# A change to a kernel

A Trainium2 kernel in raw Bass. Each change is traced through the code before it is run; then its result is given, and at the end why.

## The inputs

From the reference program:

~~~python
kernel_name = 'mk_macaron_d1_jaxref_r4_28c420'
~~~

The reference program's inputs, by name, type and shape:

~~~text
L0_attn_x: float32 [1, 4096, 256]
L0_attn_Wk: float32 [256, 256]
L0_attn_Wq: float32 [256, 256]
L0_attn_Wv: float32 [256, 256]
L0_attn_Wo: float32 [256, 256]
L0_attn_bo: float32 [256]
L0_attn_kln_g: float32 [16]
L0_attn_kln_b: float32 [16]
L0_attn_qln_g: float32 [16]
L0_attn_qln_b: float32 [16]
L0_ffn_base_W: float32 [256, 256]
L0_ffn_base_b: float32 [256]
L0_ffn_shared_A: float32 [16, 256]
L0_ffn_shared_B: float32 [256, 16]
L0_ffn_routed_A: float32 [6, 16, 256]
L0_ffn_routed_B: float32 [6, 256, 16]
L0_ffn_router_W: float32 [6, 256]
L0_ffn_router_b: float32 [6]
~~~

## The kernel

This version passes the check below. Parts that the changes do not touch are left out, as marked.

~~~python
import concourse.bass as bass
from concourse import mybir
from contextlib import ExitStack
import math
F32 = mybir.dt.float32
F16 = mybir.dt.float16
BF16 = mybir.dt.bfloat16
I32 = mybir.dt.int32
ALU = mybir.AluOpType
ACTF = mybir.ActivationFunctionType
AX = mybir.AxisListType
T, D = 4096, 256
P = 128
NT = T // P
NH, HS = 16, 16
NE, R = 6, 16
NR = (NE + 1) * R
NA = NR + NE
EPS = 1e-5
CH = 512
NC = T // CH
TC = CH // P
GH = 4
# ... lines 24 to 33 left out
RING = 5
XS = 4
ACC, SIDE = 6, 7
START_BANKS = (7, 5, 4, 3)
NW = 7
# ... lines 39 to 61 left out
UNITS, BATCHES = attention_units()
# ... lines 63 to 83 left out
def prepare(c):
    for k in range(3):
        yield 1.7, "moments1", (c, k)
    for a in range(2):
        yield 0.8, "scale1", (c, a)
# ... lines 89 to 94 stand in the diff
        if n > tiles[0]:
            yield 0.7, "squares", n - 1
        yield 0.3, "square", n
    yield 1.8, "value", (c, 0)
# ... lines 99 to 107 left out
    for stage in ("turnout", "projout"):
# ... lines 109 to 112 left out
def spread(items, first, last):
    items = list(items)
    total = sum(w for w, _, _ in items)
    at, steps = 0.0, {}
    for w, stage, n in items:
        steps.setdefault(first + int(at / total * max(last - first, 1)), []).append((stage, n))
# ... lines 119 to 133 stand in the diff
        for s in steps:
            yield from s.get(k, [])
def schedule():
    yield from startup()
    for stage, n in together(prepare(0), front(0, 0, 1)):
# ... lines 139 to 183 left out
        for stage, n in side[u]:
# ... lines 185 to 195 left out
    for _, stage, n in tail(NC - 1):
        yield stage, n
ORDER = list(schedule())
def general_order(c):
    if c == 0:
        yield from startup()
    else:
        for _, stage, n in front(0, 0, c):
# ... lines 204 to 211 stand in the diff
    if stage == "turnin0":
        return n <= 3
    if stage in ("turn1", "value"):
# ... lines 215 to 219 left out
    def up(self):
        self.n += 1
        return self.sem, 1
    def at(self):
        return self.sem, self.n
class Pass:
    def __init__(self, name, semaphore, order, banks, scalar, x, x_in):
        def s(q):
            return semaphore(f"{name}_{q}")
# ... lines 229 to 235 stand in the diff
        self.sq_ok, self.ss_ok, self.norm_ok, self.high_ok, self.low_ok = (s(q) for q in ("sq_ok", "ss_ok", "norm_ok", "high_ok", "low_ok"))
# ... lines 237 to 250 stand in the diff
def heads(t_):
    return t_.rearrange("p (h c) -> p h c", c=HS)
def build(nc, ap, out, always_general=False):
    ctx = ExitStack()
    with ctx:
        def sb(name, shape, dt=F32):
            return ctx.enter_context(nc.sbuf_tensor(name, shape, dt))
        def semaphore(name):
# ... lines 259 to 264 stand in the diff
        vf = sb("vf", [P, NT, NH, VL])
        ring = sb("ring", [P, RING * 2 * CH])
# ... lines 267 to 273 stand in the diff
        mx = ring[:, GEN0 + 2 * NH:GEN0 + 3 * NH]
        mh = ring[:, GEN0 + 3 * NH:GEN0 + 4 * NH].bitcast(F16)
# ... lines 276 to 285 stand in the diff
        oT = sb("oT", [P, CH])
        att = sb("att", [P, TC, D])
        ones = oT[0:2, 0:CH // 2].bitcast(F16)
        zeros = att[0:2 * NH, :, :].rearrange("p n d -> p (n d)").bitcast(F16)
        ident = sb("ident", [P, P])
        identh = sb("identh", [P, P], F16)
        idents = (ident, identh)
# ... lines 293 to 305 stand in the diff
        gain_rows = sb("gain_rows", [1, 4, HS])
        absg = sb("absg", [P, 4])
        size = sb("size", [P, 2])
        expo = sb("expo", [P, 2], I32)
# ... lines 310 to 316 left out
        lg, ex, fr, fp, rank = ([sb(f"{q}{f}", [P, TC, NE]) for f in range(2)] for q in ("lg", "ex", "fr", "fp", "rank"))
# ... lines 318 to 321 left out
        ss = sb("ss", [P, TC, 2 * NH])
# ... lines 323 to 325 left out
        ps = ctx.enter_context(nc.psum_tensor("ps", [P, 8 * CH], F32))
        def bank(b, n=1):
            return ps[:, b * CH:(b + n) * CH]
# ... lines 329 to 336 stand in the diff
            "gen_in", "gen_mm", "gen_max", "gen_tr", "gen_copy", "gen_out"))
        s_ok, exp_ok, mask_ok, pv, acc_read, bo_ok = (semaphore(q) for q in ("s_ok", "exp_ok", "mask_ok", "pv", "acc_read", "bo_ok"))
        def x_main(c):
            return x_all[:, c % XS, :, :]
        main = Pass("m", semaphore, ORDER, START_BANKS, on_scalar, x_main, lambda c: (x_in[c], 16))
        gen = Pass("g", semaphore, [q for c in range(NC) for q in general_order(c)], (SIDE,), lambda *_: False, lambda c: xg,
# ... lines 343 to 349 stand in the diff
        block = ctx.enter_context(nc.Block())
# ... lines 351 to 357 stand in the diff
            if n >= 1:
                e.wait_ge(K.ss_ok, n)
            if n >= TC and n % TC == 0:
                e.wait_ge(K.high_ok, n)
                e.wait_ge(K.low_ok, n)
            e.wait_ge(*K.done["qk", n])
            e.tensor_tensor(sq[:, :], qn[:, n % TC, :], qn[:, n % TC, :], ALU.mult).then_inc(K.sq_ok, 1)
        def low(e, K, c, b):
            k = TC * c + BLOCKS.index(b)
            e.wait_ge(K.high_ok, k + 1)
            e.tensor_tensor(split[:, 1, b, :], qT[k % 2][:, :], split[:, 0, b, :], ALU.subtract).then_inc(K.low_ok, 1)
        def weight_blocks(k):
# ... lines 370 to 392 stand in the diff
            n0 = c * TC + 2 * a
            return vf[:, n0:n0 + 2, :, 0:HS], bank(b).rearrange("p (n h c) -> p n h c", n=2, c=HS)
        @block.sync
        def _(sp):
            def load_x(c):
                sp.dma_start(x_main(c), x_v[:, c * TC:(c + 1) * TC, :]).then_inc(x_in[c], 16)
            def write_parts(K, c, b):
                k, t = TC * c + BLOCKS.index(b), slice(c * CH, (c + 1) * CH)
                sp.wait_ge(K.low_ok, k + 1)
                sp.dma_start(parts_d[:, b // 2, b % 2 * P:(b % 2 + 1) * P, t].rearrange("s p t -> p s t"), split[:, :, b, :]).then_inc(K.parts_out[b], 16)
                if b >= 2:
                    sp.wait_ge(K.parts_out[b], 16 * (c + 1))
                    rows = parts_d[:, 1, b % 2 * P:(b % 2 + 1) * P, t].rearrange("s (p e d) t -> s e d p t", p=4, e=2)
# ... lines 406 to 408 left out
            def fetch(K, c, g):
# ... lines 410 to 413 left out
                rows = parts_d[:, 0, g * GH * HS:(g + 1) * GH * HS, t].rearrange("s (p e d) t -> s e d p t", p=2, e=2)
                shifts = shift_d[:, g * GH:(g + 1) * GH, t].rearrange("s (p e) t -> e s p t", e=2)
                for e in range(2):
                    for i, s in enumerate(PARTS[0]):
                        sp.dma_start(queries[HR * e + HS * i:HR * e + HS * (i + 1), 2 * g:2 * g + 2, :], rows[s, e]).then_inc(K.q_in[g], 16)
                    sp.dma_start(queries[HR * e + SH:HR * e + SH + 2, 2 * g:2 * g + 2, :], shifts[e]).then_inc(K.q_in[g], 16)
            half = lambda w: w.rearrange("(b p) e -> p b e", p=P)
            load_x(0)
            sp.dma_start(raw_a[0:R, :], ap["shared_A"]).then_inc(W_IN[0], 16)
            sp.dma_start(raw_a[R:NR, :], ap["routed_A"].rearrange("e r d -> (e r) d")).then_inc(W_IN[0], 16)
# ... lines 424 to 436 stand in the diff
                sp.dma_start(keys[HR * e + SH:HR * e + SH + 2, :, :].rearrange("r p (k t) -> r (p k) t", t=CH),
# ... lines 438 to 443 stand in the diff
            value = sp.value_load(flag[0:1, 0:1], min_val=0, max_val=1)
            with sp.If(value == 0):
                sp.wait_ge(shift_in, 32)
                sp.wait_ge(ones_in, 32)
                for c in range(NC):
                    if c >= 1:
                        sp.wait_ge(gen_max, GEN_AT[TC * c])
# ... lines 451 to 480 left out
        def _(pool):
            def select(o, k, pattern, cm, op, fill):
                pool.memset(o, 0.0).then_inc(const, 1)
                pool.wait_ge(const, 2 * k + 1)
                pool.affine_select(out=o, in_=o, compare_op=op, fill=fill, base=0, pattern=pattern,
                                   channel_multiplier=cm).then_inc(const, 1)
            select(ident[:, :], 0, [[-1, P]], 1, ALU.not_equal, 1.0)
            select(identh[:, :], 1, [[-1, P]], 1, ALU.not_equal, 1.0)
# ... lines 489 to 494 stand in the diff
            pool.memset(att[:, :, :], 0.0).then_inc(const, 1)
            pool.memset(vf[:, :, :, HS:HS + 1], 1.0).then_inc(const, 1)
            for stage, n in ORDER:
# ... lines 498 to 509 left out
                elif stage == "mask":
                    tiles = probs[:, n % RING, :].rearrange("p (k t) -> p k t", t=P)
                    pool.wait_ge(exp_ok, n + 1)
                    for part in UNITS[n][3]:
                        m = pool.affine_select(out=tiles[:, part, :], in_=tiles[:, part, :], compare_op=ALU.is_ge, fill=0.0, base=0,
                                               pattern=[[0, len(range(8)[part])], [1, P]], channel_multiplier=-1)
                    m.then_inc(mask_ok, 1)
        @block.scalar
        def _(act):
            half = lambda w: w.rearrange("(b p) r -> p b r", p=P)
            for i, name in enumerate(["qln_g", "qln_b", "kln_g", "kln_b"]):
                act.dma_start(gain_rows[:, i, :], ap[name].rearrange("(a n) -> a n", a=1)).then_inc(rows_in, 16)
# ... lines 522 to 538 stand in the diff
                        act.wait_ge(pv, BATCH_OF[u - RING] + 1)
                    act.wait_ge(s_ok, u + 1)
                    act.activation(probs[:, u % RING, :], bank(2 * (u % SLOTS), 2), ACTF.Exp, bias=0.0, scale=1.0).then_inc(exp_ok, 1)
        @block.vector
        def _(dve):
            def rsqrt_seed(own, y, v, z):
                dve.wait_ge(*own.at())
                dve.tensor_scalar(z.bitcast(I32), v.bitcast(I32), 1, None, ALU.logical_shift_right).then_inc(*own.up())
# ... lines 547 to 576 left out
            def scale(K, ln, c, a):
# ... lines 578 to 582 left out
            def move(K, stage, n):
                dst, src = moved(stage, n, K.bank[stage, n])
                if stage == "value":
# ... lines 586 to 598 stand in the diff
                per_tile = lambda i: r[:, i, :].unsqueeze(2).broadcast_to([P, TC, NE])
                other = e_.unsqueeze(2).broadcast_to([P, TC, NE, NE])
                each = e_.unsqueeze(3).broadcast_to([P, TC, NE, NE])
                coef = [LN2 ** i / math.factorial(i) for i in range(10)]
                dve.wait_ge(*own.at())
                if k == 0:
                    dve.tensor_reduce(r[:, 0, :].unsqueeze(2), l, AX.X, ALU.max).then_inc(*own.up())
                    dve.wait_ge(*own.at())
                    dve.tensor_tensor(l, l, per_tile(0), ALU.subtract).then_inc(*own.up())
# ... lines 608 to 641 left out
                else:
                    dve.tensor_reduce(r[:, 2, :].unsqueeze(2), rank_, AX.X, ALU.add).then_inc(*own.up())
                    dve.wait_ge(*own.at())
                    dve.scalar_tensor_tensor(out=r[:, 3, :], in0=r[:, 1, :], scalar=1e-6, in1=r[:, 2, :], op0=ALU.mult, op1=ALU.add).then_inc(*own.up())
                    dve.wait_ge(*own.at())
                    dve.reciprocal(r[:, 3, :], r[:, 3, :]).then_inc(*own.up())
                    if c >= 1:
                        dve.wait_ge(K.hw_ok[f], 2 * c)
                    dve.wait_ge(*own.at())
                    dve.tensor_tensor(wt[f][:, :, 1:NE + 1], rank_, per_tile(3), ALU.mult).then_inc(K.wt_ok[f], 1)
# ... lines 652 to 670 stand in the diff
            def roots(K, c, k):
# ... lines 672 to 678 stand in the diff
            def norm(K, n):
                q = heads(qn[:, n % TC, :])
                dve.wait_ge(K.sq_ok, n + 1)
                dve.wait_ge(*K.own.at())
                dve.tensor_tensor(q, q, inv[:, n % TC, :].unsqueeze(2).broadcast_to([P, 2 * NH, HS]), ALU.mult).then_inc(K.norm_ok, 1)
            def turn_heads(K, c, b):
# ... lines 685 to 690 left out
                dve.wait_ge(K.ready, K.use["heads", (c, b)])
                g = 2 * (b // 2)
                dve.tensor_scalar(q, bank(K.bank["heads", (c, b)]), scaled[:, g:g + 1], scaled[:, g + 1:g + 2], ALU.mult, ALU.add).then_inc(K.read, 1)
                if c >= 1:
                    dve.wait_ge(K.parts_out[b], 16 * c)
# ... lines 696 to 710 stand in the diff
                    inner(K, int(stage[-1]), n)
                elif stage in ("route0", "route1"):
                    route(K, int(stage[-1]), *n)
                elif stage in ("outer0", "outer1"):
# ... lines 715 to 720 left out
                    norm(K, n)
                elif stage == "heads":
# ... lines 723 to 729 stand in the diff
                                         op0=ALU.mult, op1=ALU.add).then_inc(*own.up())
                dve.wait_ge(*own.at())
                dve.tensor_scalar(size[:, :], size[:, :], 1e-18, 1e18, ALU.max, ALU.min).then_inc(*own.up())
                dve.wait_ge(*own.at())
                dve.tensor_scalar(expo[:, :], size[:, :].bitcast(I32), 23, None, ALU.logical_shift_right).then_inc(*own.up())
# ... lines 735 to 737 left out
                dve.tensor_tensor(size[:, 0:1], size[:, 1:2], size[:, 0:1], ALU.subtract).then_inc(*own.up())
                dve.wait_ge(*own.at())
                dve.tensor_scalar(expo[:, 0:1], size[:, 0:1], 0.5, 127.0, ALU.mult, ALU.add).then_inc(*own.up())
                dve.wait_ge(*own.at())
                dve.tensor_scalar(expo[:, 1:2], expo[:, 0:1], -1.0, 254.0, ALU.mult, ALU.add).then_inc(*own.up())
                dve.wait_ge(*own.at())
                dve.tensor_scalar(size[:, :].bitcast(I32), expo[:, :], 23, None, ALU.logical_shift_left).then_inc(*own.up())
                dve.wait_ge(*own.at())
                for i in range(4):
                    dve.scalar_tensor_tensor(out=scaled[:, i:i + 1], in0=gains[:, i:i + 1], scalar=SCALE, in1=size[:, i // 2:i // 2 + 1],
# ... lines 748 to 753 stand in the diff
            dve.tensor_tensor(gain_rows[:, :, :], gain_rows[:, :, :], gain_rows[:, :, :], ALU.mult).then_inc(*own.up())
            dve.wait_ge(*own.at())
            dve.tensor_reduce(bound[:, 4:8].unsqueeze(2), gain_rows[:, :, :], AX.X, ALU.add).then_inc(*own.up())
            bv = bound[:, :].rearrange("p (k b c) -> p k b c", k=4, c=2)
            dve.wait_ge(bnd_root, 1)
            dve.scalar_tensor_tensor(out=bound[:, 12:14], in0=bv[:, 0, :, 0], scalar=float(HS) ** 0.5, in1=bv[:, 2, :, 1],
                                     op0=ALU.mult, op1=ALU.add).then_inc(*own.up())
            dve.wait_ge(*own.at())
            dve.tensor_tensor(bound[:, 14:15], bound[:, 12:13], bound[:, 13:14], ALU.mult).then_inc(*own.up())
            dve.wait_ge(*own.at())
            dve.tensor_scalar(bound[:, 15:16], bound[:, 14:15], SCALE * SCALE, -1.0 if always_general else SAFE, ALU.mult, ALU.is_le).then_inc(*own.up())
            dve.wait_ge(*own.at())
            dve.tensor_copy(flag[:, :], bound[:, 15:16]).then_inc(*own.up())
            dve.memset(bank(ACC), 0.0).then_inc(zeroed, 1)
            dve.wait_ge(*own.at())
            value = dve.value_load(flag[0:1, 0:1], min_val=0, max_val=1)
            with dve.If(value == 0):
# ... lines 771 to 779 stand in the diff
                        if stage == "weigh0":
                            weigh(dve, gen, 0, n)
                        elif stage == "heads":
                            low(dve, gen, *n)
                    for n in range(TC * c, TC * (c + 1)):
                        dve.wait_ge(*gen.own.at())
                        for i, (h, k, j0) in enumerate(GEN[n]):
                            dve.wait_ge(gen_mm, GEN_AT[n] + i + 1)
                            dve.tensor_reduce(mx2[:, h, k:k + 1], bank(0, 4)[:, 0:min(4 * CH, (n + 1) * P - j0)], AX.X, ALU.max).then_inc(gen_max, 1)
# ... lines 789 to 809 left out
            for stage, n in ORDER:
# ... lines 811 to 817 left out
                elif stage == "divide":
                    g = n % NG
                    tiles = bank(main.bank["divide", n]).rearrange("p (n q c) -> p n q c", n=TC, q=GH)
                    dve.wait_ge(main.ready, main.use["divide", n])
                    dve.reciprocal(den[:, :, :], tiles[:, :, :, HS]).then_inc(*main.own.up())
                    dve.wait_ge(*main.own.at())
                    dve.tensor_tensor(att[:, :, g * GH * HS:(g + 1) * GH * HS].rearrange("p n (q c) -> p n q c", q=GH), tiles[:, :, :, 0:HS],
                                      den[:, :, :].unsqueeze(3).broadcast_to([P, TC, GH, HS]), ALU.mult).then_inc(main.read, 1)
                elif stage == "projout":
                    c, a = n
# ... lines 828 to 834 stand in the diff
                return pe.matmul(o, lhsT, rhs, start=start, stop=stop, skip_group_check=True)
            def side_bank(K, key):
# ... lines 837 to 849 stand in the diff
                b = side_bank(K, key)
                pe.wait_ge(const, NCONST)
# ... lines 852 to 855 left out
                m.then_inc(K.ready, 1)
            def inner(K, f, c):
                key = (f"inner{f}", c)
                b = side_bank(K, key)
                pe.wait_ge(K.w_ok, 1)
                for a in range(2):
# ... lines 862 to 868 stand in the diff
                b = side_bank(K, key)
                pe.wait_ge(K.hw_ok[f], 2 * (c + 1))
                for i in range(TC):
                    m = pe.transpose(b[0:NR + 1, i * P:(i + 1) * P], h4[f][:, i, :], ident[:, :])
                m.then_inc(K.ready, 1)
            def outer(K, f, c, a):
# ... lines 875 to 897 stand in the diff
                pe.wait_ge(K.w_ok, 6)
                for i in range(2):
# ... lines 900 to 906 stand in the diff
                pe.wait_ge(K.norm_ok, TC * (c + 1))
                for i in range(TC):
                    m = pe.transpose(o[:, i * P:(i + 1) * P], qn[:, i, b * P:(b + 1) * P], ident[:, :])
                m.then_inc(K.ready, 1)
# ... lines 911 to 916 stand in the diff
                    turn(K, 1, *n)
                elif stage == "inner0":
# ... lines 919 to 961 left out
            def scores(u):
                c, g, blocks, _ = UNITS[u]
# ... lines 964 to 979 left out
            def values(b):
                c, g, units, masked, first, last = BATCHES[b]
# ... lines 982 to 992 left out
                blocks = sorted([(q0, h % GH, h, j, w, u, bk, col) for u in units for h, j, q0, w, bk, col in UNITS[u][2]])
# ... lines 994 to 998 left out
            for stage, n in ORDER:
# ... lines 1000 to 1010 left out
                elif stage == "turnout":
                    c, a = n
                    b = side_bank(main, (stage, n))
                    pe.wait_ge(*main.done["divide", NG * c + NG - 1])
# ... lines 1015 to 1017 left out
                    m.then_inc(main.ready, 1)
                elif stage == "projout":
                    c, a = n
                    b = side_bank(main, (stage, n))
# ... lines 1022 to 1029 stand in the diff
                elif stage == "inner1":
                    inner(main, 1, n)
                elif stage == "turnin1":
# ... lines 1033 to 1056 left out
~~~

## The check

Each version is built for the chip and then run in the instruction-level simulator with its race detector on. The run must end, and the outputs must be finite and agree with the reference within bounds. A version can fail by a data race, a semaphore race, a deadlock, NaN or inf, wrong values, a read of memory that it has not written, or a refusal by the build. The simulator fills memory that was never written with NaN and refuses most reads of bytes that still belong to an earlier tile.

## Change 1, to the kernel above

~~~diff
--- before.py
+++ after.py
@@ -89,6 +89,8 @@
     for a in range(2):
         yield 1.5, "turn1", (c, a)
     yield 0, "addbo", c
+    if c == 0:
+        yield 0, "balance", 0
     tiles = range(TC * c, TC * (c + 1))
     for n in tiles:
         yield 1.8, "qk", n
@@ -119,15 +121,11 @@
         at += w
     return steps
 def startup():
-    yield "weight", 0
-    yield "balance", 0
-    after = {("turn0", (0, 0)): [1, 2], ("inner0", 0): [3, 4], ("route0", (0, 2)): [5, 6]}
+    after = {("scale0", (0, 1)): [("sizes", 0)], ("turn0", (0, 1)): [("weight", 0)], ("route0", (0, 5)): [("weight", 1), ("weight", 2)],
+             ("turnin0", 0): [("sizes", 1)], ("outer0", (0, 1)): [("weight", 3), ("weight", 4), ("weight", 5), ("weight", 6)]}
     for _, stage, n in front(0, 0, 0):
         yield stage, n
-        for k in after.get((stage, n), []):
-            yield "weight", k
-        if (stage, n) == ("turnin0", 0):
-            yield "centre", 0
+        yield from after.get((stage, n), [])
 def together(*lists):
     steps = [spread(items, 0, 400) for items in lists]
     for k in range(401):
@@ -204,8 +202,9 @@
             yield stage, n
     for _, stage, n in prepare(c):
         yield stage, n
-BANK_STAGES = ("turn0", "turn1", "turn2", "inner0", "inner1", "turnin0", "turnin1", "outer0", "outer1", "qk", "value", "heads",
+BANK_STAGES = ("sizes", "turn0", "turn1", "turn2", "inner0", "inner1", "turnin0", "turnin1", "outer0", "outer1", "qk", "value", "heads",
                "divide", "turnout", "projout")
+SPLIT_STAGES = ("turn0", "turn1", "turn2", "turnin0", "turnin1", "turnout")
 def on_scalar(stage, n):
     if stage == "turn0":
         return n[0] <= 3
@@ -229,7 +228,8 @@
         self.x, self.x_in = x, x_in
         self.ready, self.read, self.read_act = s("ready"), s("read"), s("read_act")
         self.own = Step(s("own"))
-        self.w_turned, self.w_ok, self.centred = s("w_turned"), s("w_ok"), s("centred")
+        self.w_turned, self.w_high, self.w_ok, self.sid_ok = s("w_turned"), s("w_high"), s("w_ok"), s("sid_ok")
+        self.high_act = s("high_act")
         self.xn_ok = [s(f"xn_ok{i}") for i in range(3)]
         self.wt_ok = [s(f"wt_ok{i}") for i in range(2)]
         self.hw_ok = [s(f"hw_ok{i}") for i in range(2)]
@@ -237,14 +237,17 @@
         self.parts_out = [s(f"parts_out{b}") for b in range(4)]
         self.k_in = [[s(f"k_in{c}_{i}") for i in range(2)] for c in range(NC)]
         self.q_in = [s(f"q_in{g}") for g in range(NG)]
-        self.use, self.bank, self.done, self.last, self.scalar = {}, {}, {}, {}, scalar
+        self.use, self.bank, self.done, self.last, self.scalar, self.high = {}, {}, {}, {}, scalar, {}
         held, count, rotate = {}, {self.read: 0, self.read_act: 0}, True
         for stage, n in order:
             rotate = rotate and stage != "scores"
             if stage in BANK_STAGES:
                 i = len(self.use)
                 b = banks[i % len(banks)] if rotate else SIDE
-                reader = self.read_act if scalar(stage, n) else self.read
+                parts = stage in SPLIT_STAGES
+                if parts and scalar(stage, n):
+                    self.high[stage, n] = (self.high_act, len(self.high) + 1)
+                reader = self.read_act if scalar(stage, n) and not parts else self.read
                 count[reader] += 1
                 self.use[stage, n], self.bank[stage, n], self.last[stage, n] = i + 1, b, held.get(b)
                 self.done[stage, n] = held[b] = (reader, count[reader])
@@ -259,6 +262,7 @@
             return ctx.enter_context(nc.semaphore(name))
         parts_d = nc.dram_tensor("parts_d", [2, 2, NH * HS, T], F16, kind="Internal").ap()
         shift_d = nc.dram_tensor("shift_d", [2, NH, T], F16, kind="Internal").ap()
+        gains_d = nc.dram_tensor("gains_d", [4, P], F32, kind="Internal").ap()
         x_all = sb("x", [P, XS, TC, D])
         keys = sb("keys", [P, NH // 2, T], F16)
         queries = sb("queries", [P, NH // 2, CH], F16)
@@ -267,7 +271,7 @@
         probs = ring[:, :].rearrange("p (s c) -> p s c", s=RING)
         wraw = ring[:, 0:NW * 2 * D].rearrange("p (s a d) -> p s a d", s=NW, a=2)
         raw_a = wraw[:, 0, 0, :]
-        raw_b = wraw[:, 2, :, 0:NR]
+        raw_b = wraw[:, 2, :, 0:NR + 1]
         xg = ring[:, NW * 2 * D:(NW + 2) * 2 * D].rearrange("p (n d) -> p n d", n=TC)
         GEN0 = (NW + 2) * 2 * D
         mx2 = ring[:, GEN0:GEN0 + 2 * NH].rearrange("p (h k) -> p h k", h=NH)
@@ -276,10 +280,13 @@
         mT = ring[0:2 * NH, GEN0 + 4 * NH:GEN0 + 4 * NH + P // 2].bitcast(F16)
         area = [sb("area0", [P, 2 * CH]), sb("area1", [P, 4 * CH]), sb("area2", [P, 2 * CH])]
         xn = [q[:, 0:TC * D].rearrange("p (n d) -> p n d", n=TC) for q in area]
-        hT = [area[q][0:NR + 1, 0:CH] for q in (0, 2)]
+        hT = [area[q][0:NR + 1, 0:CH].bitcast(F16).rearrange("p (s t) -> p s t", s=2) for q in (0, 2)]
         h4 = [area[q][:, CH:CH + TC * (NR + 1)].rearrange("p (n c) -> p n c", n=TC) for q in (0, 2)]
         qn = area[1][:, :].rearrange("p (n c) -> p n c", n=TC)
-        xnT = [sb(f"xnT{i}", [P, 2, CH]) for i in range(3)]
+        xnT = [sb(f"xnT{i}", [P, 2, 2, CH], F16) for i in range(3)]
+        turners = xnT[2][:, :, :, :].rearrange("p s a t -> p (s a t)").bitcast(F32).rearrange("p (k c) -> p k c", c=P)
+        ones_sq = turners[:, NW, :]
+        centring = area[2][:, 0:P]
         sq = sb("sq", [P, CH])
         qT = (sq, sb("qT", [P, CH]))
         split = sb("split", [P, 2, 4, CH], F16)
@@ -293,13 +300,19 @@
         identb = sb("identb", [P, P], BF16)
         maskN = sb("maskN", [P, P], BF16)
         tri = sb("tri", [P, NE, NE], BF16)
-        baseT = sb("baseT", [P, 2, D])
-        aT = sb("aT", [P, 2, NA])
-        bT = sb("bT", [NR + 1, D])
-        qkT = sb("qkT", [P, 2, 2 * D])
-        vT = sb("vT", [P, 2, D])
-        woT = sb("woT", [P, 2, D])
-        wmean = sb("wmean", [P, 2, 2 * NH])
+        baseT = sb("baseT", [P, 2, 2, D], F16)
+        aT = sb("aT", [P, 2, 2, NA], F16)
+        bT = sb("bT", [NR + 1, 2, D], F16)
+        qkT = sb("qkT", [P, 2, 2, 2 * D], F16)
+        vT = sb("vT", [P, 2, 2, D], F16)
+        woT = sb("woT", [P, 2, 2, D], F16)
+        sums = sb("sums", [P, 8])
+        wf = sb("wf", [P, 4])
+        wi = sb("wi", [P, 4], I32)
+        wx = sb("wx", [P, 8])
+        wxi = sb("wxi", [P, 8], I32)
+        power = [sb(f"power{i}", [P, 8]) for i in range(2)]
+        epsq = sb("epsq", [P, 2])
         rb = sb("rb", [P, NE])
         bo = sb("bo", [P, D])
         gains = sb("gains", [P, 4])
@@ -329,8 +342,9 @@
         x_in = [semaphore(f"x_in{c}") for c in range(NC)]
         out_done = [semaphore(f"out_done{c}") for c in range(NC)]
         W_IN = [semaphore(f"w_in{k}") for k in range(NW)]
-        W_NEED = [48, 16, 16 * (NE + 1), 16, 16, 16, 16]
-        gains_in, rows_in, vec_in, bias_in = (semaphore(q) for q in ("gains_in", "rows_in", "vec_in", "bias_in"))
+        W_NEED = [48, 16, 16 * (NE + 3), 16, 16, 16, 16]
+        gains_in, rows_in, vec_in, gains_out = (semaphore(q) for q in ("gains_in", "rows_in", "vec_in", "gains_out"))
+        sums_zero, sums_ok = semaphore("sums_zero"), semaphore("sums_ok")
         ones_in, shift_in = semaphore("ones_in"), semaphore("shift_in")
         const, zeroed, bnd, bnd_root = (semaphore(q) for q in ("const", "zeroed", "bnd", "bnd_root"))
         gen_in, gen_mm, gen_max, gen_tr, gen_copy, gen_out = (semaphore(q) for q in (
@@ -343,7 +357,7 @@
                    lambda c: (gen_in, 16 * (c + 1)))
         out_v = out[0].rearrange("(n p) d -> p n d", p=P)
         x_v = ap["x"][0].rearrange("(n p) d -> p n d", p=P)
-        NCONST = 15
+        NCONST = 20
         gen_parts = {}
         GEN = {n: [(h, k, j0) for h in range(NH) for k, j0 in enumerate(range(0, (n + 1) * P, 4 * CH))] for n in range(NT)}
         GEN_AT = [sum(len(GEN[m]) for m in range(n)) for n in range(NT + 1)]
@@ -351,7 +365,7 @@
         def weigh(e, K, f, c):
             e.wait_ge(K.wt_ok[f], c + 1)
             e.wait_ge(*K.done[f"inner{f}", c])
-            e.memset(h4[f][:, :, NR:NR + 1], 1.0).then_inc(K.hw_ok[f], 1)
+            e.tensor_copy(h4[f][:, :, NR:NR + 1], power[0][:, 6:7].unsqueeze(1).broadcast_to([P, TC, 1])).then_inc(K.hw_ok[f], 1)
             e.tensor_tensor(h4[f][:, :, 0:NR].rearrange("p n (e r) -> p n e r", r=R), h4[f][:, :, 0:NR].rearrange("p n (e r) -> p n e r", r=R),
                             wt[f][:, :, :].unsqueeze(3).broadcast_to([P, TC, NE + 1, R]), ALU.mult).then_inc(K.hw_ok[f], 1)
         def square(e, K, n):
@@ -370,23 +384,23 @@
             if k == 0:
                 return [(raw_a[0:NA, ib * P:(ib + 1) * P], NA, P, ib * NA) for ib in range(2)]
             if k == 2:
-                return [(raw_b[:, ob, :], P, NR, ob * P) for ob in range(2)]
+                return [(raw_b[:, ob, :], P, NR + 1, ob * P) for ob in range(2)]
             return [(wraw[:, k, ob, ib * P:(ib + 1) * P], P, P, ib * D + ob * P) for ib in range(2) for ob in range(2)]
-        def weight_target(k):
+        def weight_target(k, part):
             b = bank(k % 3)
             if k == 0:
-                return aT[:, :, :], b[:, 0:2 * NA].rearrange("p (a c) -> p a c", a=2)
+                return aT[:, part, :, :], b[:, 0:2 * NA].rearrange("p (a c) -> p a c", a=2)
             if k == 2:
-                return bT[0:NR, :], b[0:NR, 0:D]
-            dst = {1: baseT[:, :, :], 3: qkT[:, :, 0:D], 4: qkT[:, :, D:2 * D], 5: vT[:, :, :], 6: woT[:, :, :]}[k]
+                return bT[0:NR + 1, part, :], b[0:NR + 1, 0:D]
+            dst = {1: baseT[:, part, :, :], 3: qkT[:, part, :, 0:D], 4: qkT[:, part, :, D:2 * D], 5: vT[:, part, :, :], 6: woT[:, part, :, :]}[k]
             return dst, b.rearrange("p (a c) -> p a c", a=2)
-        def moved(stage, n, b):
+        def moved(stage, n, b, part=0):
             if stage in ("turn0", "turn1", "turn2", "turnout"):
                 c, a = n
                 i = {"turn0": 0, "turn1": 1, "turn2": 2, "turnout": 2}[stage]
-                return xnT[i][:, :, a * D:(a + 1) * D], bank(b).rearrange("p (b t) -> p b t", b=2)
+                return xnT[i][:, part, :, a * D:(a + 1) * D], bank(b).rearrange("p (b t) -> p b t", b=2)
             if stage in ("turnin0", "turnin1"):
-                return hT[int(stage[-1])], bank(b)[0:NR + 1, :]
+                return hT[int(stage[-1])][:, part, :], bank(b)[0:NR + 1, :]
             if stage == "qk":
                 return qn[:, n % TC, :], bank(b)
             c, a = n
@@ -424,13 +438,11 @@
             sp.dma_start(raw_a[NR:NA, :], ap["router_W"]).then_inc(W_IN[0], 16)
             sp.dma_start(wraw[:, 1, :, :], half(ap["base_W"])).then_inc(W_IN[1], 16)
             sp.dma_start(rb[:, :], ap["router_b"].partition_broadcast(P)).then_inc(vec_in, 16)
-            sp.dma_start(bT[NR:NR + 1, :], ap["base_b"].rearrange("(a n) -> a n", a=1)).then_inc(bias_in, 16)
             for k, name in ((3, "Wq"), (4, "Wk"), (5, "Wv"), (6, "Wo")):
                 sp.dma_start(wraw[:, k, :, :], half(ap[name])).then_inc(W_IN[k], 16)
             load_x(1)
             for i, name in enumerate(["qln_g", "qln_b", "kln_g", "kln_b"]):
-                for h in range(P // HS):
-                    sp.dma_start(gains[h * HS:(h + 1) * HS, i:i + 1], ap[name].rearrange("(a n) -> a n", n=1)).then_inc(gains_in, 16)
+                sp.dma_start(gains_d[i].rearrange("(h n) -> h n", n=HS), ap[name].partition_broadcast(P // HS)).then_inc(gains_out, 16)
             sp.dma_start(bo[:, :], ap["bo"].partition_broadcast(P)).then_inc(vec_in, 16)
             sp.wait_ge(const, NCONST)
             for e in range(2):
@@ -438,6 +450,9 @@
                              ones.unsqueeze(1).broadcast_to([2, NH // 2 * NC, CH])).then_inc(ones_in, 16)
             for i in range(2):
                 sp.dma_start(shift_d.rearrange("r h t -> (r h) t")[:, i * T // 2:(i + 1) * T // 2], zeros).then_inc(shift_in, 16)
+            sp.wait_ge(gains_out, 64)
+            for i in range(4):
+                sp.dma_start(gains[:, i:i + 1], gains_d[i].rearrange("(a n) -> a n", n=1)).then_inc(gains_in, 16)
             load_x(2)
             load_x(3)
             sp.wait_ge(bnd, FLAG_STEPS)
@@ -489,6 +504,18 @@
             select(identb[:, :], 2, [[-1, P]], 1, ALU.not_equal, 1.0)
             select(maskN[:, :], 3, [[-1, P]], 1, ALU.is_ge, NEG)
             select(tri[:, :, :], 4, [[-1, NE], [1, NE]], 0, ALU.is_ge, 1.0)
+            pool.memset(ones_sq, 1.0).then_inc(const, 1)
+            pool.memset(centring, -1.0 / HS).then_inc(const, 1)
+            per_head = centring.rearrange("p (h c) -> p h c", c=HS)
+            pool.wait_ge(const, 12)
+            pool.affine_select(out=per_head, in_=per_head, compare_op=ALU.is_ge, fill=0.0, base=0, pattern=[[-HS, P // HS], [0, HS]],
+                               channel_multiplier=1).then_inc(const, 1)
+            pool.wait_ge(const, 13)
+            pool.affine_select(out=per_head, in_=per_head, compare_op=ALU.is_ge, fill=0.0, base=HS - 1, pattern=[[HS, P // HS], [0, HS]],
+                               channel_multiplier=-1).then_inc(const, 1)
+            pool.wait_ge(const, 14)
+            pool.affine_select(out=centring, in_=centring, compare_op=ALU.not_equal, fill=1.0 - 1.0 / HS, base=0, pattern=[[-1, P]],
+                               channel_multiplier=1).then_inc(const, 1)
             for f in range(2):
                 pool.memset(wt[f][:, :, 0:1], 1.0).then_inc(const, 1)
             pool.memset(oT[0:2, 0:CH // 2].bitcast(F16), SHIFT).then_inc(const, 1)
@@ -522,17 +549,30 @@
             act.dma_start(raw_b[:, :, 0:R], half(ap["shared_B"])).then_inc(W_IN[2], 16)
             for e_ in range(NE):
                 act.dma_start(raw_b[:, :, R + e_ * R:R + (e_ + 1) * R], half(ap["routed_B"][e_])).then_inc(W_IN[2], 16)
+            for b in range(2):
+                act.dma_start(raw_b[:, b, NR:NR + 1], ap["base_b"][b * P:(b + 1) * P].rearrange("(a n) -> a n", n=1)).then_inc(W_IN[2], 16)
             act.wait_ge(bnd, 3)
             act.activation(bound[:, 8:12], bound[:, 4:8], ACTF.Sqrt, bias=0.0, scale=1.0).then_inc(bnd_root, 1)
+            act.wait_ge(sums_zero, 1)
+            for k in range(NW):
+                raw = raw_a[0:NA, :] if k == 0 else raw_b if k == 2 else wraw[:, k, :, :]
+                rows = NA if k == 0 else P
+                col = k if k < 3 else k + 1
+                scrap = sq[0:rows, 0:D] if k == 0 else sq[:, 0:2 * (NR + 1)].rearrange("p (a c) -> p a c", a=2) if k == 2 else sq[:, :].rearrange("p (a c) -> p a c", a=2)
+                if k >= 1:
+                    act.wait_ge(sums_ok, k)
+                act.wait_ge(W_IN[k], W_NEED[k])
+                act.activation(scrap, raw, ACTF.Square, bias=0.0, scale=1.0, accum_out=sums[0:rows, col:col + 1]).then_inc(sums_ok, 1)
             for stage, n in ORDER:
                 if stage == "weight":
-                    dst, src = weight_target(n)
+                    dst, src = weight_target(n, 0)
                     act.wait_ge(main.w_turned, n + 1)
-                    act.activation(dst, src, ACTF.Copy).then_inc(main.w_ok, 1)
+                    act.activation(dst, src, ACTF.Copy).then_inc(main.w_high, 1)
                 elif stage in BANK_STAGES and on_scalar(stage, n):
                     act.wait_ge(main.ready, main.use[stage, n])
                     dst, src = moved(stage, n, main.bank[stage, n])
-                    act.activation(dst, src, ACTF.Copy).then_inc(main.read_act, 1)
+                    m = act.activation(dst, src, ACTF.Copy)
+                    m.then_inc(main.high_act if stage in SPLIT_STAGES else main.read_act, 1)
                 elif stage == "exp":
                     u = n
                     if u >= RING:
@@ -586,13 +626,72 @@
                     dve.wait_ge(const, NCONST)
                 dve.wait_ge(K.ready, K.use[stage, n])
                 dve.tensor_copy(dst, src).then_inc(K.read, 1)
+            def move_parts(K, stage, n):
+                high, src = moved(stage, n, K.bank[stage, n])
+                low = moved(stage, n, K.bank[stage, n], 1)[0]
+                if K.scalar(stage, n):
+                    dve.wait_ge(*K.high[stage, n])
+                else:
+                    dve.wait_ge(K.ready, K.use[stage, n])
+                    dve.tensor_copy(high, src).then_inc(*K.own.up())
+                    dve.wait_ge(*K.own.at())
+                dve.tensor_tensor(low, src, high, ALU.subtract).then_inc(K.read, 1)
+            def sizes(K, s):
+                own, key = K.own, ("sizes", s)
+                dve.wait_ge(K.ready, K.use[key])
+                dve.tensor_scalar(wf[:, :], bank(K.bank[key])[:, 0:4], 1e-30, 1e30, ALU.max, ALU.min).then_inc(K.read, 1)
+                dve.wait_ge(*K.done[key])
+                dve.tensor_scalar(wi[:, :], wf[:, :].bitcast(I32), 23, None, ALU.logical_shift_right).then_inc(*own.up())
+                dve.wait_ge(*own.at())
+                dve.tensor_copy(wf[:, :], wi[:, :]).then_inc(*own.up())
+                dve.wait_ge(*own.at())
+                dve.tensor_scalar(wi[:, :], wf[:, :], -0.5, 71.5, ALU.mult, ALU.add).then_inc(*own.up())
+                dve.wait_ge(*own.at())
+                dve.tensor_copy(wf[:, :], wi[:, :]).then_inc(*own.up())
+                dve.wait_ge(*own.at())
+                col = lambda t_, i: t_[:, i:i + 1]
+                if s == 0:
+                    dve.tensor_tensor(col(wx, 7), col(wf, 1), col(wf, 2), ALU.subtract).then_inc(*own.up())
+                    dve.tensor_copy(wx[:, 0:3:2], wf[:, 0:3:2]).then_inc(*own.up())
+                    dve.tensor_scalar(col(wx, 4), col(wf, 0), -1.0, None, ALU.mult).then_inc(*own.up())
+                    dve.wait_ge(*own.at())
+                    dve.tensor_scalar(col(wx, 7), col(wx, 7), 6.0, 12.0, ALU.add, ALU.min).then_inc(*own.up())
+                    dve.wait_ge(*own.at())
+                    dve.scalar_tensor_tensor(out=col(wx, 6), in0=col(wf, 0), scalar=2.0, in1=col(wx, 7), op0=ALU.add, op1=ALU.min).then_inc(*own.up())
+                    dve.wait_ge(*own.at())
+                    dve.tensor_tensor(col(wx, 1), col(wx, 6), col(wf, 2), ALU.add).then_inc(*own.up())
+                    dve.tensor_tensor(col(wx, 3), col(wx, 6), col(wf, 0), ALU.subtract).then_inc(*own.up())
+                    dve.wait_ge(*own.at())
+                    dve.tensor_scalar(col(wx, 5), col(wx, 1), -1.0, -1.0, ALU.mult, ALU.add).then_inc(*own.up())
+                else:
+                    dve.tensor_copy(wx[:, 0:4], wf[:, :]).then_inc(*own.up())
+                    dve.tensor_scalar(wx[:, 4:6], wf[:, 0:2], 2.0, None, ALU.mult).then_inc(*own.up())
+                    dve.scalar_tensor_tensor(out=col(wx, 6), in0=col(wf, 2), scalar=-1.0, in1=col(wf, 3), op0=ALU.mult, op1=ALU.subtract).then_inc(*own.up())
+                dve.wait_ge(*own.at())
+                dve.tensor_scalar(wx[:, :], wx[:, :], -126.0, 126.0, ALU.max, ALU.min).then_inc(*own.up())
+                dve.wait_ge(*own.at())
+                dve.tensor_scalar(wxi[:, :], wx[:, :], 127.0, None, ALU.add).then_inc(*own.up())
+                dve.wait_ge(*own.at())
+                dve.tensor_scalar(power[s][:, :].bitcast(I32), wxi[:, :], 23, None, ALU.logical_shift_left).then_inc(*own.up())
+                dve.wait_ge(const, NCONST)
+                dve.wait_ge(*own.at())
+                for i in range(3 if s == 0 else 4):
+                    square_ = centring if s == 1 and i < 2 else ident[:, :]
+                    dve.tensor_scalar(turners[:, 3 * s + i, :], square_, col(power[s], i), None, ALU.mult).then_inc(K.sid_ok, 1)
+                if s == 1:
+                    dve.tensor_scalar(epsq[:, :], power[1][:, 4:6], EPS, None, ALU.mult).then_inc(*own.up())
+            def weight_low(K, k):
+                high, src = weight_target(k, 0)
+                dve.wait_ge(K.w_high, k + 1)
+                dve.tensor_tensor(weight_target(k, 1)[0], src, high, ALU.subtract).then_inc(K.w_ok, 1)
             def inner(K, f, c):
                 key = (f"inner{f}", c)
                 tiles = bank(K.bank[key])[:, 0:TC * NA].rearrange("p (n c) -> p n c", n=TC)
                 dve.wait_ge(vec_in, 32)
                 dve.wait_ge(K.ready, K.use[key])
-                dve.tensor_tensor(lg[f][:, :, :], tiles[:, :, NR:NA], rb[:, :].unsqueeze(1).broadcast_to([P, TC, NE]), ALU.add).then_inc(*K.own.up())
-                dve.tensor_copy(h4[f][:, :, 0:NR], tiles[:, :, 0:NR]).then_inc(K.read, 1)
+                dve.scalar_tensor_tensor(out=lg[f][:, :, :], in0=tiles[:, :, NR:NA], scalar=power[0][:, 4:5],
+                                         in1=rb[:, :].unsqueeze(1).broadcast_to([P, TC, NE]), op0=ALU.mult, op1=ALU.add).then_inc(*K.own.up())
+                dve.tensor_scalar(h4[f][:, :, 0:NR], tiles[:, :, 0:NR], power[0][:, 3:4], None, ALU.mult).then_inc(K.read, 1)
             def route(K, f, c, k):
                 own, l, e_, ip_, fp_, fr_ = K.own, lg[f][:, :, :], ex[f][:, :, :], ip[f][:, :, :], fp[f][:, :, :], fr[f][:, :, :]
                 gt_, eq_, rank_, r = gt[f][:, :, :, :], eq[f][:, :, :, :], rank[f][:, :, :], r3[f]
@@ -652,19 +751,8 @@
             def outer(K, f, c, a):
                 key, x = (f"outer{f}", (c, a)), K.x(c)[:, 2 * a:2 * a + 2, :]
                 dve.wait_ge(K.ready, K.use[key])
-                dve.scalar_tensor_tensor(out=x, in0=bank(K.bank[key]).rearrange("p (n d) -> p n d", n=2), scalar=0.5, in1=x,
+                dve.scalar_tensor_tensor(out=x, in0=bank(K.bank[key]).rearrange("p (n d) -> p n d", n=2), scalar=power[0][:, 5:6], in1=x,
                                          op0=ALU.mult, op1=ALU.add).then_inc(K.read, 1)
-            def centre(K):
-                def per_head(w):
-                    return w.rearrange("p a (h c) -> p a h c", c=HS)
-                dve.wait_ge(K.w_ok, 5)
-                dve.tensor_reduce(wmean[:, :, :].unsqueeze(3), per_head(qkT[:, :, :]), AX.X, ALU.add).then_inc(*K.own.up())
-                dve.wait_ge(*K.own.at())
-                dve.tensor_scalar(wmean[:, :, :], wmean[:, :, :], 1.0 / HS, None, ALU.mult).then_inc(*K.own.up())
-                dve.wait_ge(*K.own.at())
-                for ib in range(2):
-                    dve.tensor_tensor(heads(qkT[:, ib, :]), heads(qkT[:, ib, :]),
-                                      wmean[:, ib, :].unsqueeze(2).broadcast_to([P, 2 * NH, HS]), ALU.subtract).then_inc(K.centred, 1)
             def sum_squares(K, n):
                 dve.wait_ge(K.sq_ok, n + 1)
                 dve.tensor_reduce(ss[:, n % TC, :].unsqueeze(2), heads(sq[:, :]), AX.X, ALU.add).then_inc(K.ss_ok, 1)
@@ -672,7 +760,9 @@
                 v, y, z = (t_[:, :, :].rearrange("p n h -> p (n h)") for t_ in (ss, inv, tmp))
                 if k == 0:
                     dve.wait_ge(K.ss_ok, TC * (c + 1))
-                    dve.tensor_scalar(v, v, 1.0 / HS, EPS, ALU.mult, ALU.add).then_inc(*K.own.up())
+                    for i in range(2):
+                        part = ss[:, :, i * NH:(i + 1) * NH]
+                        dve.tensor_scalar(part, part, 1.0 / HS, epsq[:, i:i + 1], ALU.mult, ALU.add).then_inc(*K.own.up())
                     rsqrt_seed(K.own, y, v, z)
                 else:
                     rsqrt_steps(K.own, y, v, z, k)
@@ -696,15 +786,19 @@
                 dve.wait_ge(*K.done["heads", (c, b)])
                 dve.tensor_copy(split[:, 0, b, :], q).then_inc(K.high_ok, 1)
             def front_and_heads(K, stage, n):
-                if stage == "centre":
-                    centre(K)
-                elif stage == "balance":
+                if stage == "balance":
                     balance(K)
+                elif stage == "sizes":
+                    sizes(K, n)
+                elif stage == "weight":
+                    weight_low(K, n)
                 elif stage in ("moments0", "moments1", "moments2"):
                     moments(K, int(stage[-1]), *n)
                 elif stage in ("scale0", "scale1", "scale2"):
                     scale(K, int(stage[-1]), *n)
-                elif stage in ("turn0", "turn1", "turn2", "turnin0", "turnin1", "turnout", "qk", "value"):
+                elif stage in SPLIT_STAGES:
+                    move_parts(K, stage, n)
+                elif stage in ("qk", "value"):
                     if not K.scalar(stage, n):
                         move(K, stage, n)
                 elif stage in ("inner0", "inner1"):
@@ -723,7 +817,7 @@
                     turn_heads(K, *n)
             def balance(K):
                 own = K.own
-                dve.wait_ge(gains_in, 16 * 4 * P // HS)
+                dve.wait_ge(gains_in, 64)
                 dve.scalar_tensor_tensor(out=absg[:, :], in0=gains[:, :], scalar=-1.0, in1=gains[:, :], op0=ALU.mult, op1=ALU.max).then_inc(*own.up())
                 dve.wait_ge(*own.at())
                 dve.scalar_tensor_tensor(out=size[:, :], in0=absg[:, 0::2], scalar=float(HS) ** 0.5, in1=absg[:, 1::2],
@@ -748,6 +842,7 @@
                                              op0=ALU.mult, op1=ALU.mult).then_inc(*own.up())
                 K.balanced = own.at()
             own = Step(bnd)
+            dve.memset(sums[:, :], 0.0).then_inc(sums_zero, 1)
             dve.wait_ge(rows_in, 64)
             dve.tensor_reduce(bound[:, 0:4].unsqueeze(2), gain_rows[:, :, :], AX.X, ALU.max, apply_absolute_value=True).then_inc(*own.up())
             dve.wait_ge(*own.at())
@@ -771,9 +866,9 @@
                 for c in range(NC):
                     for stage, n in general_order(c):
                         if stage == "weight":
-                            dst, src = weight_target(n)
+                            dst, src = weight_target(n, 0)
                             dve.wait_ge(gen.w_turned, n + 1)
-                            dve.tensor_copy(dst, src).then_inc(gen.w_ok, 1)
+                            dve.tensor_copy(dst, src).then_inc(gen.w_high, 1)
                         elif stage == "square":
                             square(dve, gen, n)
                         front_and_heads(gen, stage, n)
@@ -828,7 +923,8 @@
                     x = x_main(c)[:, 2 * a:2 * a + 2, :]
                     dve.wait_ge(bo_ok, c + 1)
                     dve.wait_ge(main.ready, main.use[stage, n])
-                    dve.tensor_tensor(x, bank(main.bank[stage, n]).rearrange("p (n d) -> p n d", n=2), x, ALU.add).then_inc(main.read, 1)
+                    dve.scalar_tensor_tensor(out=x, in0=bank(main.bank[stage, n]).rearrange("p (n d) -> p n d", n=2), scalar=power[1][:, 6:7], in1=x,
+                                             op0=ALU.mult, op1=ALU.add).then_inc(main.read, 1)
         @block.tensor
         def _(pe):
             def mm(o, lhsT, rhs, start, stop):
@@ -837,13 +933,24 @@
                 if K.last[key]:
                     pe.wait_ge(*K.last[key])
                 return bank(K.bank[key])
+            def mm_parts(o, lhsT, rhs, start, stop):
+                mm(o, lhsT(0), rhs(0), start, False)
+                mm(o, lhsT(0), rhs(1), False, False)
+                return mm(o, lhsT(1), rhs(0), False, stop)
+            def sizes(K, s):
+                key = ("sizes", s)
+                b = side_bank(K, key)
+                pe.wait_ge(const, NCONST)
+                pe.wait_ge(sums_ok, 3 if s == 0 else NW)
+                mm(b[:, 0:4], ones_sq, sums[:, 4 * s:4 * s + 4], True, True).then_inc(K.ready, 1)
             def weight(K, k):
                 if k >= 3:
                     pe.wait_ge(K.w_ok, k - 2)
-                pe.wait_ge(const, NCONST)
+                pe.wait_ge(K.sid_ok, k + 1)
                 pe.wait_ge(W_IN[k], W_NEED[k])
-                for src, rows, cols, at in weight_blocks(k):
-                    m = pe.transpose(bank(k % 3)[0:cols, at:at + rows], src, ident[0:rows, 0:rows])
+                blocks = weight_blocks(k)
+                for i, (src, rows, cols, at) in enumerate(blocks):
+                    m = mm(bank(k % 3)[0:cols, at:at + rows], src, turners[0:rows, k, 0:rows], i == 0, i == len(blocks) - 1)
                 m.then_inc(K.w_turned, 1)
             def turn(K, ln, c, a):
                 key = (f"turn{ln}", (c, a))
@@ -862,7 +969,8 @@
                     pe.wait_ge(*K.done[f"turn{2 * f}", (c, a)])
                 for i in range(TC):
                     for ib in range(2):
-                        m = mm(b[:, i * NA:(i + 1) * NA], xnT[2 * f][:, ib, i * P:(i + 1) * P], aT[:, ib, :], i == 0 and ib == 0, i == TC - 1 and ib == 1)
+                        m = mm_parts(b[:, i * NA:(i + 1) * NA], lambda s: xnT[2 * f][:, s, ib, i * P:(i + 1) * P], lambda s: aT[:, s, ib, :],
+                                     i == 0 and ib == 0, i == TC - 1 and ib == 1)
                 m.then_inc(K.ready, 1)
             def turn_inner(K, f, c):
                 key = (f"turnin{f}", c)
@@ -875,23 +983,22 @@
                 key = (f"outer{f}", (c, a))
                 b = side_bank(K, key)
                 pe.wait_ge(K.w_ok, 3)
-                pe.wait_ge(bias_in, 16)
                 pe.wait_ge(*K.done[f"turnin{f}", c])
                 for i in range(2):
                     t = slice((2 * a + i) * P, (2 * a + i + 1) * P)
                     o = b[:, i * D:(i + 1) * D]
-                    mm(o, xnT[2 * f][:, 0, t], baseT[:, 0, :], i == 0, False)
-                    mm(o, xnT[2 * f][:, 1, t], baseT[:, 1, :], False, False)
-                    m = mm(o, hT[f][:, t], bT[:, :], False, i == 1)
+                    for ib in range(2):
+                        mm_parts(o, lambda s: xnT[2 * f][:, s, ib, t], lambda s: baseT[:, s, ib, :], i == 0 and ib == 0, False)
+                    m = mm_parts(o, lambda s: hT[f][:, s, t], lambda s: bT[:, s, :], False, i == 1)
                 m.then_inc(K.ready, 1)
             def project(K, n):
                 c, t = n // TC, slice(n % TC * P, (n % TC + 1) * P)
                 b = side_bank(K, ("qk", n))
-                pe.wait_ge(K.centred, 2)
+                pe.wait_ge(K.w_ok, 5)
                 for i in range(2):
                     pe.wait_ge(*K.done["turn1", (c, i)])
                 for ib in range(2):
-                    m = mm(b, xnT[1][:, ib, t], qkT[:, ib, :], ib == 0, ib == 1)
+                    m = mm_parts(b, lambda s: xnT[1][:, s, ib, t], lambda s: qkT[:, s, ib, :], ib == 0, ib == 1)
                 m.then_inc(K.ready, 1)
             def value(K, c, a):
                 b = side_bank(K, ("value", (c, a)))
@@ -900,7 +1007,8 @@
                     pe.wait_ge(*K.done["turn1", (c, i)])
                 for i in range(2):
                     for ib in range(2):
-                        m = mm(b[:, i * D:(i + 1) * D], xnT[1][:, ib, (2 * a + i) * P:(2 * a + i + 1) * P], vT[:, ib, :], i == 0 and ib == 0, i == 1 and ib == 1)
+                        m = mm_parts(b[:, i * D:(i + 1) * D], lambda s: xnT[1][:, s, ib, (2 * a + i) * P:(2 * a + i + 1) * P],
+                                     lambda s: vT[:, s, ib, :], i == 0 and ib == 0, i == 1 and ib == 1)
                 m.then_inc(K.ready, 1)
             def turn_heads(K, c, b):
                 o = side_bank(K, ("heads", (c, b)))
@@ -911,6 +1019,8 @@
             def front_and_heads(K, stage, n):
                 if stage == "weight":
                     weight(K, n)
+                elif stage == "sizes":
+                    sizes(K, n)
                 elif stage == "turn0":
                     turn(K, 0, *n)
                 elif stage == "turn1":
@@ -1022,8 +1132,8 @@
                     pe.wait_ge(*main.done["turnout", n])
                     for i in range(2):
                         for ib in range(2):
-                            m = mm(b[:, i * D:(i + 1) * D], xnT[2][:, ib, (2 * a + i) * P:(2 * a + i + 1) * P], woT[:, ib, :],
-                                   i == 0 and ib == 0, i == 1 and ib == 1)
+                            m = mm_parts(b[:, i * D:(i + 1) * D], lambda s: xnT[2][:, s, ib, (2 * a + i) * P:(2 * a + i + 1) * P],
+                                         lambda s: woT[:, s, ib, :], i == 0 and ib == 0, i == 1 and ib == 1)
                     m.then_inc(main.ready, 1)
                 elif stage == "turn2":
                     turn(main, 2, *n)
~~~

### Trace

1. Hunks in order.
- Schedule: `balance` moves into `prepare(0)`; `startup` gains `sizes` and new anchors; `centre` goes.
- `Pass`: `BANK_STAGES`/`SPLIT_STAGES`, `w_high`, `sid_ok`, `high_act`, `high`.
- Buffers: `gains_d`, `raw_b` one column wider, `hT`, `xnT` and the weights as f16 pairs, `turners`/`ones_sq` over `xnT[2]`, `centring` over `area[2]`, small tiles.
- Semaphores: `W_NEED[2]`, `gains_out`, `sums_zero`, `sums_ok`, `NCONST` 20.
- SP: gains go through DRAM. Pool: builds the constants. ACT: seven squares, then high copies.
- DVE: `move_parts`, `sizes`, `weight_low`, rescaled `inner`, `outer`, `roots`, `projout`.
- PE: `mm_parts`, `sizes`, weights turned by a matmul.

2. NCONST. Five selects give 10. `ones_sq` makes 11, `centring` 12, three affine selects 15, two `wt` memsets 17, `oT` 18, `att` 19, `vf` 20. The Pool waits 12, 13 and 14 each precede a select that needs exactly the instructions counted. The count agrees.

3. Centring values. The selects keep `p-16h >= 0` and `15+16h-p >= 0`, then set the diagonal to 1-1/16. Inside a head the rest is -1/16. A weight block computes `src.T @ turner` with output features on the partitions, so Wq and Wk are centred over outputs. This replaces `centre`.

4. Aliases. `xnT[2]` is 2*2*512*2 = 4096 bytes, or 8 squares of 128 fp32: seven turners plus `ones_sq` at index 7. Could a turnout or turn2 copy overwrite a turner in use? Those copies wait on `ready` of a PE transpose issued after weight 6, and the Trainium skill (TensorE page) says matmuls start and complete in program order. `centring` is read by DVE in `sizes 1`, before any LN 2 stage. The general pass has only front 0 and prepare stages, so both areas survive for the second run of `sizes` in main.

5. Sums. DVE memsets `sums`, and ACT waits `sums_zero`. Columns are 0,1,2 and 4,5,6,7; column 3 stays 0 and is clamped to 1e-30. Rows 118 to 127 of column 0 are zero from the memset. PE waits `sums_ok` 3 and reads 0:4 while ACT may write column 4: disjoint. ACT waits `sums_ok` k before reusing the scrap in `sq`. Later users of `sq` follow qk, which needs `w_ok` 5, hence `sid_ok` 4, hence `sums_ok` 7. That closes it.

6. Loads. `W_IN[2]` gets one shared, six routed and two `base_b` DMAs: 9*16 = 144, equal to `16 * (NE + 3)`. Gains: four DRAM writes reach `gains_out` 64 before the reads issue, and four reads give `gains_in` 64, the new wait. Each read is [128,1] from 128 floats.

7. Weight turning. Weight 0 waits `sid_ok` 1; turners are written 0,1,2 then 3 to 6, one increment each. Start is true only for the first block of a bank. Are later blocks sound? By the Trainium skill (PSUM page), the first clears the bits of the whole bank in the quadrants written, and later blocks write other columns of the same quadrants, so they overwrite. Weight 3 into bank 0 waits `w_ok` 1, given by the DVE low part, itself after ACT's `w_high`. Weight 6 waits `w_ok` 4. No PE write meets a reader.

8. Deadlock. PE `sizes 0` is issued before turn0 and needs ACT squares 0 to 2. These need `bnd` 3 and weight DMAs issued before SP's const wait; ACT gives `bnd_root` before the squares. DVE waits for `sizes 0`, then makes turners 0 to 2. Inner0 needs `w_ok` 1, emitted after turn0 (0,1). Outer0 needs 3, emitted at route0 (0,5). Does that key exist? The list of route steps is in left-out lines; the printed lines neither confirm nor deny it. Weights 3 to 6 follow outer0 (0,1), before prepare(0).

9. Split copies. `len(self.high) + 1` gives 1, 2, ... in ACT's order. DVE waits that value, then subtracts and raises `read`. `done` for split stages names `read`, so PE waits for both halves, and ACT and DVE never read the bank together. ACT's overwrite of the old high half waits on `ready` of a later PE transpose, after the matmuls that read it.

10. Scales. For biased exponent E of the squared norm, w = 71.5-E/2, about 8-(E-127)/2, so scaled norm is near 2^8. For s=0, column 6 is c = min(w0+2, w1-w2+6, 12), column 1 is c+w2, column 3 is c-w0. Low-rank product: 2^c * 2^w2. Base: 2^(c+w2). Bias row: `power[0][:, 6:7]` = 2^c times 2^w2. All agree, and column 5 removes them with 0.5. Logits use 2^-w0. Base norm is at most about 2^14 and the row of ones at most 4096: inside f16.

11. For s=1, q and k have eps times 2^(2w), and the normalization removes the scale. v and output carry w5+w6, removed by column 6; `bo` is added apart. Column 7 of `wx` is left from s=0 and finite.

12. DVE hazards in `sizes`: each read follows `own.at()` or `K.done[key]`. The three writes to `wx` are disjoint and the next wait covers all. In `roots` the two half updates are disjoint and the seed waits both. `epsq` is covered by later waits on `own`.

13. Balance. It now precedes qk and heads of chunk 0 in both passes, before `K.balanced` is needed. The order within a list survives `spread`.

14. Operands. The f16 pairs occupy the old fp32 bytes; new tiles add about 200 bytes against 256 removed with `wmean`. GpSimd's new copy reads and writes SBUF only. DVE low parts take one PSUM input and write SBUF. `h4` ends at 512+4*113 = 964.

15. Bank rotation shifts by two uses before the first `scores`. `last` is recomputed from `held`; the waits in `scores` are left out.

16. Forecast. No printed line yields a fault. The riskiest new access is the turners over `xnT[2]`, closed by PE program order plus `ready`. The remaining risk lies in the left-out route count and score waits. A pass is expected.

Verdict before the run: it passes the check (chance of passing: 79 in 100).

### Result

The version passed the check. It also gave the right result on a Trainium2 chip.

## Why change 1 passed

A near version failed with a data race:

~~~text
RaceCondition: Single-core race (core 0)
WRITE(sq) without proper synchronization with prior op WRITE(sq) which is Activation instruction #15, but this WRITE is only synchronized with Activation instructions through #0.
Prior Instruction I-1926 : ACT Activation wait:S[w_in0]>=48 out=[dt.float32@sq_set:[[512, 118], [1, 256]], dt.float32@sums_set:[[8, 118], [1, 1]]] in=[dt.float32@ring_set:[[5120, 118], [1, 256]], 0, 1, 0] func=ActivationFunctionType.Square  update:S[sums_ok]++1
[cut]
~~~

From that version to this one:

~~~diff
--- before.py
+++ after.py
@@ -358,5 +358,5 @@
         out_v = out[0].rearrange("(n p) d -> p n d", p=P)
         x_v = ap["x"][0].rearrange("(n p) d -> p n d", p=P)
-        NCONST = 23
+        NCONST = 20
         gen_parts = {}
         GEN = {n: [(h, k, j0) for h in range(NH) for k, j0 in enumerate(range(0, (n + 1) * P, 4 * CH))] for n in range(NT)}
@@ -560,4 +560,6 @@
                 col = k if k < 3 else k + 1
                 scrap = sq[0:rows, 0:D] if k == 0 else sq[:, 0:2 * (NR + 1)].rearrange("p (a c) -> p a c", a=2) if k == 2 else sq[:, :].rearrange("p (a c) -> p a c", a=2)
+                if k >= 1:
+                    act.wait_ge(sums_ok, k)
                 act.wait_ge(W_IN[k], W_NEED[k])
                 act.activation(scrap, raw, ACTF.Square, bias=0.0, scale=1.0, accum_out=sums[0:rows, col:col + 1]).then_inc(sums_ok, 1)
~~~

The easiest place to break was the scrap output of ACT's seven squares. Every `act.activation(scrap, raw, ACTF.Square, ...)` writes its unused result into `sq` from column 0, while its sum goes to a separate column of `sums`. So k = 1 to 6 each overwrite bytes of the one before. `W_IN[k]` orders only the load, not the earlier square. What keeps it right is `if k >= 1: act.wait_ge(sums_ok, k)`: square k starts after k squares have completed, and only these squares increment `sums_ok`.

The near version lacked those two lines. It also set `NCONST` to 23, while the printed Pool lines raise `const` only 20 times, so its waits for `NCONST` could not have been met; the message does not report that second fault, and step 2's count is what rules it out here. The message names the k = 0 square as the prior op: `wait:S[w_in0]>=48`, 118 partitions by 256 columns of `sq`, `update:S[sums_ok]++1`. The later write is not named; it is likely the k = 1 square, which covers all 512 columns. The rule comes from the message: between two overlapping ACT writes the checker wants a completion wait or an explicit drain, even though both are on one engine.

Nobody reads the scrap before `sq` is rewritten: its first real user, `square`, waits for qk, which needs `w_ok` 5. A disordered scrap would therefore likely do no harm on a chip; not run.

The trace in hindsight. Step 5 decided it: it quotes `sums_ok` k as the wait before the scrap in `sq` is reused. One link there is understated: "hence `sid_ok` 4". `w_ok` 5 means weight 4 is done, and `pe.wait_ge(K.sid_ok, k + 1)` makes that 5. The conclusion holds, since turners 3 and 4 both come from `sizes 1`, after `sums_ok` 7.

Step 16 ranks the turners over `xnT[2]` as riskiest; the near run points to `sq`. Step 8 (route steps) and step 15 (waits in `scores`) rested on left-out lines, as did step 14's placing of the copy on GpSimd. The pass settles the first two doubts for the simulator, and the right result on the chip agrees.

To carry over. When a loop of ACT reductions with `accum_out` gets a shared scrap tile for the unused main output, check that each write to it waits for completion of the previous one, even on the same engine.
